# A change to a kernel

A Trainium2 kernel in raw Bass. Each change is traced through the code before it is run; then its result is given, and at the end why.

## The inputs

From the reference program:

~~~python
kernel_name = 'mk_pixart_resid_d1_seqx_r4_e6dc56'
~~~

The reference program's inputs, by name, type and shape:

~~~text
x: float32 [4, 512, 256]
cond_1024: float32 [4, 256]
ctx_1024: float32 [4, 512, 256]
mask_BxS_bf0: bool [4, 512]
mask_BxS2_bf0: bool [4, 512]
L0_xcond_n1_w: float32 [6, 512, 256]
L0_xcond_n1_b: float32 [6, 512]
L0_xcond_n2_w: float32 [6, 512, 256]
L0_xcond_n2_b: float32 [6, 512]
L0_xcond_n3_w: float32 [6, 512, 256]
L0_xcond_n3_b: float32 [6, 512]
L0_xcond_qkv_w: float32 [6, 768, 256]
L0_xcond_so_w: float32 [6, 256, 256]
L0_xcond_cq_w: float32 [6, 256, 256]
L0_xcond_ck_w: float32 [6, 256, 256]
L0_xcond_cv_w: float32 [6, 256, 256]
L0_xcond_co_w: float32 [6, 256, 256]
L0_xcond_f1_w: float32 [6, 1024, 256]
L0_xcond_f1_b: float32 [6, 1024]
L0_xcond_f2_w: float32 [6, 256, 1024]
L0_xcond_f2_b: float32 [6, 256]
L0_ffn_router_w: float32 [256, 8]
L0_ffn_router_b: float32 [8]
L0_ffn_w1: float32 [8, 256, 512]
L0_ffn_b1: float32 [8, 512]
L0_ffn_w2: float32 [8, 512, 256]
L0_ffn_b2: float32 [8, 256]
~~~

## The kernel

This version passes the check below. Parts that the changes do not touch are left out, as marked.

~~~python
from contextlib import ExitStack
import numpy as np
import concourse.bass as bass
from concourse import mybir
F32, BF16, U8, U32 = mybir.dt.float32, mybir.dt.bfloat16, mybir.dt.uint8, mybir.dt.uint32
ALU, ACT, AX = mybir.AluOpType, mybir.ActivationFunctionType, mybir.AxisListType.X
NL, D, H, DFF, HD = 6, 256, 16, 1024, 16
B, S = 4, 512
T = B * S
NE, FE, CAP = 8, 512, 640
P = 128
KD = D // P
TT = S // P
NT = T // P
CT = CAP // P
NJ = 2 * B
EPS = 1e-5
ROW = D + 4
# ... lines 19 to 41 stand in the diff
K_PARTS = (0, 1, 0, 2, 1, 0)
NPROD = len(Q_PARTS)
HALF = 64
BLOCK = NPROD // 2 * HD
FIRST_ROWS = BLOCK + 1
ROWS = HALF + BLOCK + 2
VROW = H * (HD + 1) + HD
FT = DFF // P
CHUNKS_PER_LAYER = 200
DVE_PER_LAYER = 196
EXP_SET = "natural_log_exp_and_others"
class Place:
    def __init__(self):
        self.layer = 0
    def at(self, count, per_layer):
        return count + self.layer * per_layer
    def jobs(self, k, per_job):
        return self.at(k * per_job, NJ * per_job)
def is_cross(k):
    return k % NJ >= B
def head_of(g, i):
    return H // 2 * (i // 2) + 2 * g + i % 2
def first_rows(e):
    return HALF * e
def second_rows(e):
    return HALF * (1 - e)
def run_slots(eng, place, head0, slot):
    head0()
    slot(0, p2=False, p1=True, tail=False, head=True)
    slot(1, p2=True, p1=True, tail=False, head=True)
    with eng.Fori(0, NL - 1) as layer:
        place.layer = layer
        for k in range(2, 2 + NJ):
            slot(k, p2=True, p1=True, tail=True, head=True)
    place.layer = NL - 2
    for k in range(2 + NJ, 2 * NJ):
        slot(k, p2=True, p1=True, tail=True, head=k + 1 < 2 * NJ)
    slot(2 * NJ, p2=True, p1=False, tail=True, head=False)
    slot(2 * NJ + 1, p2=False, p1=False, tail=True, head=False)
def build(nc, a, out):
# ... lines 82 to 222 left out
def layers(nc, a, x, mod, ident, identb, eps, maskrow, rows, acc, s_pad):
    with ExitStack() as ctx:
# ... lines 225 to 263 left out
        ps1 = psum("ps1", 4)
        ps2 = psum("ps2", RING2)
        psv = psum("psv", 1)
        side = psum("side", 1)
        s_wself = sem("wself_loaded")
        s_wcross = sem("wcross_loaded")
        s_wffn = sem("wffn_loaded")
        s_table = sem("tables_loaded")
        s_ctx = sem("context_loaded")
        s_bounce = [sem(f"bounce_written{i}") for i in range(2)]
        s_first = [sem(f"first_rows_loaded{i}") for i in range(2)]
        s_second = [sem(f"second_rows_loaded{i}") for i in range(2)]
        s_mload = [sem(f"shift_loaded{i}") for i in range(2)]
        s_init = sem("stack_ones_set")
        s_vones = sem("v_ones_set")
        s_p1full = sem("scores_ready")
        s_p1free = sem("scores_reduced")
        s_p2full = sem("shifted_ready")
        s_prob = sem("probs_ready")
        s_pv = sem("pv_unit_done")
        s_os = sem("pv_group_copied")
        s_full = sem("chunk_filled")
        s_read = sem("chunk_read")
        s_gelu = sem("gelu_done")
        s_var = sem("variance_ready")
        s_ln = sem("log_ready")
        s_guess = sem("rstd_guess_ready")
        s_xnat = sem("normed_ready")
        s_rot = sem("rope_done")
        s_hi = sem("high_part_ready")
        s_r1 = sem("high_residual_ready")
        s_mid = sem("mid_part_ready")
        s_low = sem("low_part_ready")
        s_mpart = sem("shift_parts_ready")
        s_bias = sem("ffn_bias_added")
        s_dve = sem("dve_step")
        blk = ctx.enter_context(nc.Block())
        FIRST_DMAS = 16 * 6
        SECOND_DMAS = 16 * 4
# ... lines 303 to 312 stand in the diff
                return plan
            def put(*names):
                for name in names:
                    for c, at in enumerate(places[name]):
                        plan[at].append((name, c))
            if tail:
                put("T1", "T2", "O")
            if p1:
# ... lines 321 to 331 stand in the diff
        number, start = {}, {}
        for k in range(-1, 2 * NJ + 2):
            start[k] = len(number)
            for at, names in sorted(slot_chunks(k).items()):
                for name in names:
                    number[(k, *name)] = len(number)
        assert start[2 + NJ] - start[2] == CHUNKS_PER_LAYER
        def wait_filled(eng, place, k, what, c):
            eng.wait_ge(s_full, place.at(number[(k, what, c)] + 1, CHUNKS_PER_LAYER))
        def wait_read(eng, place, k, what, c):
            eng.wait_ge(s_read, place.at(number[(k, what, c)] + 1, CHUNKS_PER_LAYER))
        def cross_before(j):
            return (j // NJ) * B + max(0, j % NJ - B) if j > 0 else 0
        def norm_index(k, what):
            return min(k + 1, 2 * NJ) + (what == "LT" and k + 1 < 2 * NJ) + cross_before(k - 2)
        def norms(place, k, what, add=0):
            return place.at(norm_index(k, what) + add, NJ + B)
        def norm_row(k, what):
            if what == "LT":
                j = k - 2
                return 3 * (j // NJ) + 2, j % B
            j = k + 1
            return 3 * (j // NJ) + (1 if is_cross(j) else 0), j % B
        @blk.sync
        def _(sp):
            place = Place()
            def at_layer(name, k):
                layer = place.layer + k // NJ
                ap = a[name]
                return ap[bass.ds(layer, 1)] if not isinstance(layer, int) else ap[layer:layer + 1]
            def load_self(k):
                for i in range(4):
                    sp.dma_start(wself[:, i, :, :], at_layer("wself", k)[:, i].rearrange("l (k p) o -> p (l k) o", p=P)).then_inc(s_wself, 16)
            def load_cross_ffn(k):
                for i in range(4):
                    sp.dma_start(wcross[:, i, :, :], at_layer("wcross", k)[:, i].rearrange("l (k p) o -> p (l k) o", p=P)).then_inc(s_wcross, 16)
                sp.dma_start(wf1[:, :, :], at_layer("f1T", k).rearrange("l (k p) o -> p (l k) o", p=P)).then_inc(s_wffn, 16)
                sp.dma_start(wf2[:, :, :], at_layer("f2T", k).rearrange("l (k p) o -> p (l k) o", p=P)).then_inc(s_wffn, 16)
                sp.dma_start(f1b[:, :], at_layer("f1b", k).rearrange("l p f -> p (l f)")).then_inc(s_wffn, 16)
                sp.dma_start(f2b[:, :], at_layer("f2b", k).to_broadcast([P, D])).then_inc(s_wffn, 16)
            def shift_rows(k, j, hf):
                wait_read(sp, place, k, "M", hf)
# ... lines 374 to 388 left out
            def load_first(j, hf):
                if j >= 2:
                    sp.wait_ge(s_p2full, place.jobs(j - 2, 64) + 32 * (hf + 1))
                row = j % NJ
# ... lines 393 to 425 left out
            def slot(k, p2, p1, tail, head):
                side_done = place.at(start[k], CHUNKS_PER_LAYER)
                if k % NJ == 2 and p1:
                    sp.wait_ge(s_full, side_done)
                    load_cross_ffn(k)
                if head and is_cross(k + 1):
                    wait_filled(sp, place, k, "HV", 1)
                    b = (k + 1) % B
                    sp.dma_start(ctxT[:, :, :], a["ctxT"].rearrange("(k p) n -> p k n", p=P)[:, :, b * S:(b + 1) * S]).then_inc(s_ctx, 16)
                if k % NJ == 6 and k < NJ:
                    sp.wait_ge(s_full, side_done)
                    load_self(k + NJ)
# ... lines 438 to 441 left out
                if head:
                    write_and_load(k + 1)
                if p1:
                    shift_rows(k, k, 0)
                if head:
                    load_first(k + 1, 1)
                    load_second(k + 1, 1)
                e = k - NJ - 2
# ... lines 450 to 455 left out
        def _(pool):
# ... lines 457 to 467 left out
            def split(k, j, w):
                done = place.jobs(j, 2) + w
                wait_read(pool, place, k, ("HQ", "HK")[w], 1)
# ... lines 471 to 480 left out
                elif j:
# ... lines 482 to 489 left out
            def slot(k, p2, p1, tail, head):
                if head:
                    split(k, k + 1, 0)
                    split(k, k + 1, 1)
                if tail and is_cross(k - 2):
                    j = k - 2
                    tiles = slice(TT * (j % B), TT * (j % B + 1))
                    pool.wait_ge(s_xnat, norms(place, k, "LT", 1))
                    pool.wait_ge(s_wffn, place.at(64 * (j // NJ + 1), 64))
                    nc.gpsimd.tensor_tensor(x[:, tiles, :], x[:, tiles, :], f2b[:, None, :].to_broadcast([P, TT, D]),
# ... lines 500 to 502 left out
        def _(pe):
# ... lines 504 to 509 left out
            def transposes(bank, tiles):
                for i, tile in enumerate(tiles):
# ... lines 512 to 524 left out
            def side_work(k, what, c):
                if what == "T1":
# ... lines 527 to 529 left out
                elif what == "T2":
                    if c == 0:
                        wait_read(pe, place, k, "T1", 2)
                        wait_read(pe, place, k, "T1", 3)
                    transposes(begin(k, what, c), [anat[:, t, c * P:(c + 1) * P] for t in range(TT)])
                elif what == "O":
                    if c == 0:
                        wait_read(pe, place, k, "T2", 0)
                        wait_read(pe, place, k, "T2", 1)
                    w = wcross if is_cross(k - 2) else wself
                    project(begin(k, what, c), w[:, 3], aT, 2 * c, KD)
                elif what in ("HT", "LT"):
# ... lines 542 to 544 left out
                elif what in ("HQ", "HK", "HV"):
                    j = k if what == "HV" else k + 1
                    i = ("HQ", "HK", "HV").index(what)
                    if i == 0 and c == 0:
                        wait_read(pe, place, k, "HT", 0)
                        wait_read(pe, place, k, "HT", 1)
                        pe.wait_ge(s_wcross if is_cross(j) else s_wself, place.at(64 * (j // NJ + 1), 64))
# ... lines 552 to 559 left out
                elif what == "M":
# ... lines 561 to 567 left out
                elif what == "F1":
                    th, cc = divmod(c, 4)
                    if c == 0:
                        wait_read(pe, place, k, "LT", 0)
                        wait_read(pe, place, k, "LT", 1)
                        pe.wait_ge(s_wffn, place.at(64 * ((k - 2) // NJ + 1), 64))
# ... lines 574 to 581 left out
                elif what == "F2":
# ... lines 583 to 625 left out
            def slot(k, p2, p1, tail, head):
                plan = slot_chunks(k)
                for u in range(SLOT_UNITS):
                    if p2:
                        pass2(k - 1, u, 0)
                    if p1:
# ... lines 632 to 635 left out
                    for what, c in plan[2 * u]:
# ... lines 637 to 641 left out
                    elif u == 0 and tail:
# ... lines 643 to 645 left out
                    for what, c in plan[2 * u + 1]:
# ... lines 647 to 649 left out
        def _(act):
# ... lines 651 to 659 left out
            def copy_group(k, j, g):
                if g == 0 and k >= 2:
                    wait_filled(act, place, k, "T1", 3)
                act.wait_ge(s_pv, place.jobs(j, 16) + 4 * g + 4)
                nc.scalar.activation(osum[:, g, :], psv[:, 0, :], ACT.Copy).then_inc(s_os, 1)
            def rstd_guess(k, what):
                act.wait_ge(s_var, norms(place, k, what, 1))
                nc.scalar.activation(lnv[:, :], mv[:, :, 1], ACT.Ln, bias=eps[:, 0:1]).then_inc(s_ln, 1)
                act.wait_ge(s_ln, norms(place, k, what, 1))
                nc.scalar.activation(y0[:, :], lnv[:, :], ACT.Exp, scale=-0.5).then_inc(s_guess, 1)
            def modulate(k, what, c):
# ... lines 671 to 680 left out
                nc.scalar.activation((nT if what == "LT" else xnT)[:, c, :], side[:, 0, :], ACT.Identity, scale=g, bias=be).then_inc(s_read, 1)
            def hi(j, w):
                act.wait_ge(s_rot, place.jobs(j, 4) + 2 * w + 2)
                if j > 0:
                    act.wait_ge(s_bounce[w], place.jobs(j, PART_DMAS))
                nc.scalar.activation(parts[w][:, 0, :, :], rot[:, :, :], ACT.Copy).then_inc(s_hi, 1)
            def mid(j, w):
                act.wait_ge(s_r1, place.jobs(j, 2) + w + 1)
                nc.scalar.activation(parts[w][:, 1, :, :], rot[:, :, :], ACT.Copy).then_inc(s_mid, 1)
            def gelu(k, th):
                wait_read(act, place, k, "F1", 4 * th + 3)
                nc.scalar.activation(hT[th][:, :, :], hT[th][:, :, :], ACT.Gelu).then_inc(s_gelu, 1)
                act.preload_act_table_set(EXP_SET)
            def side_work(k, what, c):
                bank = side[:, 0, :]
                if what in ("HT", "LT"):
                    modulate(k, what, c)
                elif what == "T2":
                    wait_filled(act, place, k, what, c)
                    nc.scalar.activation(aT[:, c, :], bank, ACT.Copy).then_inc(s_read, 1)
                elif what == "HV":
                    wait_filled(act, place, k, what, c)
                    if k >= 2:
                        act.wait_ge(s_pv, place.jobs(k - 1, 16))
                    dst = v[k % 2][:, 2 * c:2 * c + 2, 0:H * (HD + 1)].rearrange("p t (h e) -> p t h e", h=H)[:, :, :, 0:HD]
                    nc.scalar.activation(dst, bank.rearrange("p (t h d) -> p t h d", t=2, h=H), ACT.Copy).then_inc(s_read, 1)
                elif what == "M":
                    j = k - 1 if c == 1 else k
                    wait_filled(act, place, k, what, c)
                    if j > 0:
                        act.wait_ge(s_mload[c], place.jobs(j, 32))
                    nc.scalar.activation(mrow[:, c, :], bank[0:16, :], ACT.Copy).then_inc(s_read, 1)
            def head0():
                rstd_guess(-1, "HT")
                for c in range(2):
                    modulate(-1, "HT", c)
                hi(0, 0)
                mid(0, 0)
                hi(0, 1)
                mid(0, 1)
# ... lines 721 to 727 stand in the diff
                        exp(k - 1, u, 2 * half)
                        exp(k - 1, u, 2 * half + 1)
                    if half == 1:
                        if u == 0 and tail:
                            copy_group(k, k - 2, TT - 1)
                        elif u and p2 and u % TT == 0:
# ... lines 734 to 748 stand in the diff
            place = Place()
            steps = [0]
            def step(ins):
                steps[0] += 1
                ins.then_inc(s_dve, 1)
                return steps[0]
            def wait_step(n):
                dve.wait_ge(s_dve, place.at(n, DVE_PER_LAYER))
            def stats(k, what, t):
                j = k - 2 if what == "LT" else k + 1
                if t == 0:
                    if what == "LT":
                        wait_read(dve, place, k, "O", 1)
                    elif steps[0]:
                        wait_step(steps[0])
                step(nc.vector.bn_stats(st[:, t, :], x[:, TT * (j % B) + t, :]))
            def aggregate(what):
                wait_step(steps[0])
                nc.vector.memset(fence_at[:, :], 0.0)
                for t in range(TT):
                    n = step(nc.vector.bn_aggr(mv[:, t, :], st[:, t, :]))
                wait_step(n)
                nc.vector.tensor_scalar(ve[:, :], mv[:, :, 1], EPS, None, ALU.add).then_inc(s_var, 1)
            def normalise(k, what):
                j = k - 2 if what == "LT" else k + 1
                dve.wait_ge(s_guess, norms(place, k, what, 1))
                wait_step(step(nc.vector.scalar_tensor_tensor(lnv[:, :], y0[:, :], -0.5, y0[:, :], ALU.mult, ALU.mult)))
                wait_step(step(nc.vector.tensor_tensor(lnv[:, :], lnv[:, :], ve[:, :], ALU.mult)))
                wait_step(step(nc.vector.scalar_tensor_tensor(y0[:, :], lnv[:, :], 1.5, y0[:, :], ALU.add, ALU.mult)))
            def normed(k, what, t):
                j = k - 2 if what == "LT" else k + 1
                ins = nc.vector.tensor_scalar(xnat[:, t, :], x[:, TT * (j % B) + t, :], mv[:, t, 0:1], y0[:, t:t + 1],
                                              ALU.subtract, ALU.mult)
                if t == TT - 1:
                    ins.then_inc(s_xnat, 1)
            def maximum(j, n):
                m, t = divmod(n, TT)
                dve.wait_ge(s_p1full, place.jobs(j, PAIRS) + n + 1)
                out_at = negmax[:, m // 4, t, :].rearrange("p (e j) -> p e j", e=2)[:, :, m % 4:m % 4 + 1].rearrange("p e j -> p (e j)")
                nc.vector.tensor_reduce(out_at, ps1[:, 2 * (n % 2):2 * (n % 2) + 2, :], AX, ALU.max,
                                        negate=True).then_inc(s_p1free, 1)
            def shift_parts(j, hf):
                dve.wait_ge(s_p1free, place.jobs(j, PAIRS) + 16 * (hf + 1))
                by_side = lambda ap: ap[:, hf, :, :].rearrange("p t (e j) -> p t e j", e=2)
                wait_step(step(nc.vector.tensor_copy(mpart[:, hf, :, :, 0, :], by_side(negmax))))
                wait_step(step(nc.vector.tensor_tensor(by_side(mres), by_side(negmax), mpart[:, hf, :, :, 0, :], ALU.subtract)))
                nc.vector.tensor_copy(mpart[:, hf, :, :, 1, :], by_side(mres)).then_inc(s_mpart, 1)
            def side_work(k, what, c):
                if what not in ("T1", "HQ", "HK", "O", "F1", "F2"):
                    return
                wait_filled(dve, place, k, what, c)
                bank = side[:, 0, :]
                if what == "T1":
                    heads = bank.rearrange("p (h e) -> p h e", h=H)
                    wait_step(step(nc.vector.reciprocal(recip[:, c, :], heads[:, :, HD])))
                    nc.vector.tensor_tensor(anat[:, c, :].rearrange("p (h d) -> p h d", h=H), heads[:, :, 0:HD],
                                            recip[:, c, :, None].to_broadcast([P, H, HD]), ALU.mult).then_inc(s_read, 1)
                elif what in ("HQ", "HK"):
                    j, w = k + 1, int(what == "HK")
                    if c == 0:
                        if j == 0 and w == 0:
                            dve.wait_ge(s_table, 32)
                        else:
                            dve.wait_ge(s_rot, place.jobs(j, 4) + 2 * w)
                    first, second = (cos, sin) if c == 0 else (sin, cos)
                    nc.vector.tensor_tensor(ropep[:, c, :], bank, first[:, :], ALU.mult)
                    nc.vector.tensor_tensor(ropep[:, 2 + c, :], bank, second[:, :], ALU.mult).then_inc(s_read, 1)
                elif what == "F1":
                    th, cc = divmod(c, 4)
                    for i in range(2):
                        f = 2 * cc + i
                        ins = nc.vector.tensor_scalar(hT[th][:, f, :], bank[:, i * D:(i + 1) * D], f1b[:, f:f + 1], None, ALU.add)
                    ins.then_inc(s_read, 1)
                elif what == "F2":
                    j = k - 2
                    t = TT * (j % B) + c
                    if c == 0:
                        dve.wait_ge(s_bias, place.at(cross_before(j) + 1, B))
                    nc.vector.tensor_tensor(x[:, t, :], x[:, t, :], bank[:, 0:D], ALU.add).then_inc(s_read, 1)
                else:
                    j = k - 2
                    t0 = TT * (j % B) + 2 * c
                    nc.vector.tensor_tensor(x[:, t0:t0 + 2, :], x[:, t0:t0 + 2, :], bank.rearrange("p (t d) -> p t d", t=2),
                                            ALU.add).then_inc(s_read, 1)
            def head0():
                for t in range(TT):
                    stats(-1, "HT", t)
                aggregate("HT")
                normalise(-1, "HT")
                for t in range(TT):
                    normed(-1, "HT", t)
                for what, c in slot_chunks(-1)[0]:
                    side_work(-1, what, c)
                for b in range(2):
                    nc.vector.memset(v[b][:, :, :], 1.0).then_inc(s_vones, 1)
            def slot(k, p2, p1, tail, head):
                if k == 2:
                    steps_at_loop[0] = steps[0]
# ... lines 847 to 875 stand in the diff
            run_slots(dve, place, head0, slot)
def experts(nc, a, x, ident, eps, out, rows, acc, s_pad):
    with ExitStack() as ctx:
        sb = lambda name, shape, dt=F32: ctx.enter_context(nc.sbuf_tensor(name, shape, dt))
        sem = lambda name: ctx.enter_context(nc.semaphore(name))
        xin = sb("xin", [P, NT, D])
        zrow = sb("zrow", [P, NT, ROW])
        zT = sb("zT", [P, KD, T])
        rw = sb("rw", [P, KD, NE])
        rb = sb("rb", [P, NE])
        b2 = sb("b2", [P, NE, D])
        b1 = sb("b1", [P, NE, FE // P])
        token = sb("token", [P, NT], U32)
        w1 = sb("w1", [P, 2, KD, FE])
        w2 = sb("w2", [P, 2, FE // P, D])
        xg = sb("xg", [P, 3, CT, ROW])
        gT = sb("gT", [P, 2, KD, 3 * P])
        hg = sb("hg", [P, 2, FE // P, 3 * P])
        yb = sb("yb", [P, 2, CT, D])
        gate = sb("gate", [P, NE, CT])
        first = sb("first", [P, NE, CT])
        st = sb("est", [P, NT, 6])
        mv = sb("emv", [P, NT, 2])
        lnv = sb("elnv", [P, NT])
        y0 = sb("ey0", [P, NT])
        ve = sb("eve", [P, NT])
        lg = sb("lg", [P, NT, NE])
        pr = sb("pr", [P, NT, NE])
        mx = sb("mx", [P, NT])
        top = sb("top", [P, NT, NE])
        idx = sb("idx", [P, NT, NE], U32)
        idxf = sb("idxf", [P, NT, 2])
        lane = sb("lane", [P, NE])
        spare = sb("spare", [P, 2, NT])
        pick = sb("pick", [P, 2, NT, NE])
        pickb = sb("pickb", [P, NT, NE], BF16)
        upper = sb("upper", [P, P], BF16)
        ones = sb("ones", [P, P], BF16)
        base = sb("base", [P, NT, NE])
        rank = sb("rank", [P, NT, NE])
        tot = sb("tot", [P, NT, NE])
        at = sb("at", [P, 2, NT])
# ... lines 918 to 954 left out
        PARTS = [(e, h) for e in range(NE) for h in range(2)]
        tiles_of = lambda h: range(3) if h == 0 else range(3, CT)
        @blk.sync
        def _(sp):
            x_tiles = a["x"].rearrange("(t p) d -> p t d", p=P)
            for i in range(NT // TT):
                tiles = slice(TT * i, TT * (i + 1))
                sp.dma_start(xin[:, tiles, :], x_tiles[:, tiles, :]).then_inc(s_xin[i], 16)
# ... lines 963 to 972 left out
            for i in range(NT // TT):
                tiles = slice(TT * i, TT * (i + 1))
                sp.wait_ge(s_sum, i + 1)
                sp.dma_start(acc[0:T, :].rearrange("(t p) d -> p t d", p=P)[:, tiles, :], x[:, tiles, :]).then_inc(s_acc, 16)
# ... lines 977 to 1017 left out
        def _(pe):
# ... lines 1019 to 1037 left out
            nc.tensor.matmul(ps[:, 4, 0:NT * NE], ones[:, :], picks, start=True, stop=True).then_inc(s_count, 1)
            pe.wait_ge(s_goal, 1)
            def gather_T(n):
                e, h = PARTS[n]
                if h == 0:
                    pe.wait_ge(s_xg[e % 3], 16 * (e // 3 + 1))
                for k in range(KD):
                    if n:
                        pe.wait_ge(s_gTr, KD * (n - 1) + k + 1)
                    for i, j in enumerate(tiles_of(h)):
                        tr = nc.tensor.transpose(ps[:, k, i * P:(i + 1) * P], xg[:, e % 3, j, k * P:(k + 1) * P], ident[:, :])
                    tr.then_inc(s_gTf, 1)
            def hidden(n):
                e, h = PARTS[n]
                cols = P * len(tiles_of(h))
                pe.wait_ge(s_gTr, KD * (n + 1))
                if h == 0:
                    pe.wait_ge(s_w[e % 2], 32 * (e // 2 + 1))
                for f in range(FTE):
                    if n:
                        pe.wait_ge(s_g, FTE * (n - 1) + f + 1)
                    for k in range(KD):
                        mm = nc.tensor.matmul(ps[:, 2 + f, 0:cols], w1[:, e % 2, k, f * P:(f + 1) * P], gT[:, n % 2, k, 0:cols],
                                              start=(k == 0), stop=(k == KD - 1))
                    mm.then_inc(s_hf, 1)
            def outputs(n):
                e, h = PARTS[n]
                tiles = list(tiles_of(h))
                for i, j in enumerate(tiles):
                    m = 3 * e + j // 2 if h == 0 else 3 * e + 2
                    bank = ps[:, 6 + m % 2, :]
                    col = D * (i % 2)
                    if col == 0 and m >= 2:
                        pe.wait_ge(s_yr, m - 1)
                    for f in range(FTE):
                        if i == 0:
                            pe.wait_ge(s_g, FTE * n + f + 1)
                        mm = nc.tensor.matmul(bank[:, col:col + D], hg[:, n % 2, f, i * P:(i + 1) * P], w2[:, e % 2, f, :],
                                              start=(f == 0), stop=(f == FTE - 1))
                    if i % 2 == 1 or i == len(tiles) - 1:
# ... lines 1078 to 1087 stand in the diff
            act.preload_act_table_set(EXP_SET)
            act.wait_ge(s_var, 1)
            nc.scalar.activation(lnv[:, :], mv[:, :, 1], ACT.Ln, bias=eps[:, 0:1]).then_inc(s_ln, 1)
            act.wait_ge(s_ln, 1)
            nc.scalar.activation(y0[:, :], lnv[:, :], ACT.Exp, scale=-0.5).then_inc(s_guess, 1)
            for n in range(NT // TT * KD):
                tt, k = divmod(n, KD)
                act.wait_ge(s_zTf, n + 1)
                nc.scalar.activation(zT[:, k, tt * S:(tt + 1) * S], ps[:, n % 2, :], ACT.Copy).then_inc(s_zTr, 1)
            act.wait_ge(s_max, 1)
            nc.scalar.activation(pr[:, :, :], lg[:, :, :], ACT.Exp).then_inc(s_exp, 1)
            def gelu(n):
                e, h = PARTS[n]
                cols = P * len(tiles_of(h))
                for f in range(FTE):
                    act.wait_ge(s_hf, FTE * n + f + 1)
                    if f == 0 and n >= 2:
                        act.wait_ge(s_yf, 3 * (n // 2 - 1) + (2 if h == 0 else 3))
                    nc.scalar.activation(hg[:, n % 2, f, 0:cols], ps[:, 2 + f, 0:cols], ACT.Gelu, bias=b1[:, e, f:f + 1]).then_inc(s_g, 1)
            def gated(n):
                e, h = PARTS[n]
                act.wait_ge(s_gate, e + 1)
                for j in tiles_of(h):
                    act.wait_ge(s_yr, 3 * e + j // 2 + 1 if h == 0 else 3 * e + 3)
                    nc.scalar.activation(yb[:, e % 2, j, :], yb[:, e % 2, j, :], ACT.Copy, scale=gate[:, e, j:j + 1]).then_inc(s_yg, 1)
            gelu(0)
            for n in range(len(PARTS)):
                if n + 1 < len(PARTS):
                    gelu(n + 1)
                gated(n)
        @blk.vector
        def _(dve):
            steps = [0]
            def link(ins):
                steps[0] += 1
                ins.then_inc(s_d, 1)
                dve.wait_ge(s_d, steps[0])
            def each(make, n=NT):
                for t in range(n):
                    ins = make(t)
                    if t < n - 1:
                        steps[0] += 1
                        ins.then_inc(s_d, 1)
                link(ins)
            for i in range(NT // TT):
                tiles = slice(TT * i, TT * (i + 1))
                dve.wait_ge(s_xin[i], 16)
                nc.vector.tensor_tensor(x[:, tiles, :], x[:, tiles, :], xin[:, tiles, :], ALU.add).then_inc(s_sum, 1)
# ... lines 1136 to 1171 left out
            link(nc.vector.reciprocal(lnv[:, :], mx[:, :]))
            link(nc.vector.tensor_copy(zrow[:, :, D + 1:D + 2], idxf[:, :, 0:1]))
            link(nc.vector.tensor_tensor(zrow[:, :, D + 2:D + 4], top[:, :, 0:2], lnv[:, :, None].to_broadcast([P, NT, 2]), ALU.mult))
            dve.wait_ge(s_count, 1)
            link(nc.vector.tensor_copy(tot[:, :, :], ps[:, 4, 0:NT * NE].rearrange("p (t e) -> p t e", e=NE)))
            for t in range(1, NT):
                link(nc.vector.tensor_tensor(base[:, t, :], base[:, t - 1, :], tot[:, t - 1, :], ALU.add))
            link(nc.vector.tensor_tensor(rank[:, :, :], base[:, :, :], ps[:, 3, 0:NT * NE].rearrange("p (t e) -> p t e", e=NE), ALU.add))
            link(nc.vector.tensor_tensor(pick[:, :, :, :], pick[:, :, :, :], rank[:, None, :, :].to_broadcast([P, 2, NT, NE]), ALU.mult))
            link(nc.vector.tensor_reduce(at[:, :, :], pick[:, :, :, :], AX, ALU.add))
            link(nc.vector.tensor_scalar(kept[:, :, :], at[:, :, :], float(CAP), None, ALU.is_lt))
            by_pick = idxf[:, :, :].rearrange("p t i -> p i t")
            link(nc.vector.scalar_tensor_tensor(goal[:, :, :], by_pick, float(CAP), at[:, :, :], ALU.mult, ALU.add))
            link(nc.vector.tensor_tensor(goal[:, :, :], goal[:, :, :], spare[:, :, :], ALU.subtract))
            link(nc.vector.tensor_tensor(goal[:, :, :], goal[:, :, :], kept[:, :, :], ALU.mult))
            link(nc.vector.tensor_tensor(goal[:, :, :], goal[:, :, :], spare[:, :, :], ALU.add))
            nc.vector.tensor_copy(goalu[:, :, :], goal[:, :, :]).then_inc(s_goal, 1)
            def gates(e):
                dve.wait_ge(s_xg[e % 3], 16 * (e // 3 + 1))
                g0, g1 = xg[:, e % 3, :, D + 2], xg[:, e % 3, :, D + 3]
                link(nc.vector.tensor_scalar(first[:, e, :], xg[:, e % 3, :, D + 1], float(e), None, ALU.is_equal))
                link(nc.vector.tensor_tensor(gate[:, e, :], g0, first[:, e, :], ALU.mult))
                link(nc.vector.tensor_scalar(first[:, e, :], first[:, e, :], -1.0, 1.0, ALU.mult, ALU.add))
                link(nc.vector.tensor_tensor(first[:, e, :], first[:, e, :], g1, ALU.mult))
                nc.vector.tensor_tensor(gate[:, e, :], gate[:, e, :], first[:, e, :], ALU.add).then_inc(s_gate, 1)
            def read_T(n):
                e, h = PARTS[n]
                cols = P * len(tiles_of(h))
                for k in range(KD):
                    dve.wait_ge(s_gTf, KD * n + k + 1)
                    if k == 0 and n >= 2:
                        dve.wait_ge(s_hf, FTE * (n - 1))
                    nc.vector.tensor_copy(gT[:, n % 2, k, 0:cols], ps[:, k, 0:cols]).then_inc(s_gTr, 1)
            def biased(n):
                e, h = PARTS[n]
                if h == 0 and e >= 2:
                    dve.wait_ge(s_add, 16 * CT * (e - 1))
                for first_tile, count in (((0, 2), (2, 1)) if h == 0 else ((3, 2),)):
                    m = 3 * e + (first_tile // 2 if h == 0 else 2)
                    dve.wait_ge(s_yf, m + 1)
# ... lines 1212 to 1224 stand in the diff
    inv = np.float32(1.0) / np.power(np.float32(10000.0), (np.arange(half, dtype=np.float32) / np.float32(half))).astype(np.float32)
    ang = (np.arange(S, dtype=np.float32)[:, None] * inv.astype(np.float32)).astype(np.float32)
    rows = np.repeat(ang.T, H, axis=0).astype(np.float64)
    return np.cos(rows).astype(np.float32), np.sin(rows).astype(np.float32)
def empty_rows():
    rows = np.zeros((CAP, ROW), np.float32)
    rows[:, D] = (T + np.arange(CAP, dtype=np.uint32)).view(np.float32)
    return rows
def kernel(**inputs):
    import concourse.bacc as bacc
    from concourse.bass_utils import run_bass_kernel_spmd
    g = {n: np.asarray(v) for n, v in inputs.items()}
    w = lambda n: g["L0_xcond_" + n]
    c = np.ascontiguousarray
    T_ = lambda m: m.transpose(0, 2, 1)
    order = np.arange(D).reshape(H, 2, HD // 2).transpose(1, 2, 0).reshape(-1)
    qkv = w("qkv_w")
    inner = np.concatenate([head_of(g, i) * HD + np.arange(HD) for g in range(H // 4) for i in range(4)])
    cos, sin = rope_tables()
    arrays = {
        "x": c(g["x"].reshape(T, D)),
        "condT": c(g["cond_1024"].T),
        "ctxT": c(g["ctx_1024"].reshape(T, D).T),
        "mask": c(g["mask_BxS_bf0"].view(np.uint32)),
        "mask2": c(g["mask_BxS2_bf0"].view(np.uint32)),
        "nwT": c(np.stack([T_(w(f"n{i}_w")) for i in (1, 2, 3)], axis=1).reshape(3 * NL, D, 2 * D)),
        "nb": c(np.stack([w(f"n{i}_b") for i in (1, 2, 3)], axis=1).reshape(3 * NL, 4, P).transpose(2, 0, 1)),
        "wself": c(np.stack([T_(qkv[:, order]), T_(qkv[:, D + order]), T_(qkv[:, 2 * D:]), T_(w("so_w"))[:, inner]], axis=1)),
        "wcross": c(np.stack([T_(w("cq_w")[:, order]), T_(w("ck_w")[:, order]), T_(w("cv_w")), T_(w("co_w"))[:, inner]], axis=1)),
        "f1T": c(T_(w("f1_w"))),
        "f2T": c(T_(w("f2_w"))),
        "f1b": c(w("f1_b").reshape(NL, FT, P).transpose(0, 2, 1)),
        "f2b": c(w("f2_b")),
        "cos": cos,
        "sin": sin,
        "rw": c(g["L0_ffn_router_w"]),
        "rb": c(g["L0_ffn_router_b"].reshape(1, NE)),
        "w1": c(g["L0_ffn_w1"]),
        "b1": c(g["L0_ffn_b1"].reshape(NE, FE // P, P).transpose(2, 0, 1)),
        "w2": c(g["L0_ffn_w2"]),
# ... lines 1265 to 1275 left out
~~~

## The check

Each version is built for the chip and then run in the instruction-level simulator with its race detector on. The run must end, and the outputs must be finite and agree with the reference within bounds. A version can fail by a data race, a semaphore race, a deadlock, NaN or inf, wrong values, a read of memory that it has not written, or a refusal by the build. The simulator fills memory that was never written with NaN and refuses most reads of bytes that still belong to an earlier tile. The race detector takes semaphore waits and drains, with what follows from them, as order. Queue order serves between TensorE's matmuls and transposes, except in the row-tile case below; on another engine it does not order a compute instruction's write after an earlier compute instruction's read, whatever the distance. It also counts as data races, when nothing orders them, two engines on one PSUM bank and 32-partition quadrant, reads included; two matmuls from different row tiles of one tiling mode into one bank and quadrant; and two Pool instructions in which different Q7 cores both read or both write the same 16 partitions, the cores being counted from each operand's start partition. A wait on an engine's compute instruction covers its earlier compute instructions. Most reads of SBUF or PSUM bytes last written under another tensor's name are refused, padding included.

## Change 1, to the kernel above

~~~diff
--- before.py
+++ after.py
@@ -19,23 +19,24 @@
 PAD_DMAS = NE + 1
 RING2 = 2
 PAIRS = 32
-SHORT_PLACES = {
-    "HV": [1, 3], "T1": [2, 4, 5, 7], "HT": [6, 8], "HQ": [9, 10], "HK": [12, 14],
-    "T2": [15, 17], "O": [19, 21],
+SHORT = {
+    "M": [23, 0], "HV": [1, 3], "T1": [2, 4, 6, 8], "HT": [5, 7], "HQ": [9, 11], "HK": [13, 15],
+    "T2": [16, 18], "O": [19, 21], "SPLIT": (13, 15, 19, 21),
+    "LN_NEXT": dict(stats=[22, 22, 23, 23], aggregate=24, guess=25, newton=26, tiles=[27, 27, 28, 28]),
 }
-LONG_PLACES = {
-    "HV": [1, 3], "T1": [2, 4, 5, 7], "HT": [6, 8], "T2": [9, 10], "O": [11, 12], "HQ": [13, 14],
-    "HK": [15, 16], "LT": [17, 18], "F1": [19, 20, 21, 22, 23, 24, 25, 26], "F2": [27, 28, 30, 31],
+SHORT_AFTER_LONG = {
+    "M": [24, 0], "HV": [1, 3], "T1": [2, 4, 6, 8], "HT": [7, 9], "HQ": [10, 12], "HK": [14, 16],
+    "T2": [17, 18], "O": [20, 21], "SPLIT": (14, 16, 20, 22),
+    "LN_HT": dict(stats=[0, 0, 0, 0], aggregate=1, guess=2, newton=3, tiles=[3, 4, 4, 5]),
+    "LN_NEXT": dict(stats=[22, 22, 23, 23], aggregate=24, guess=25, newton=26, tiles=[27, 27, 28, 28]),
 }
-SHORT_SHIFT, LONG_SHIFT = (23, 0), (29, 0)
-NORM_PLACES = {
-    "HT": dict(stats=[0, 0, 1, 1], aggregate=1, newton=3, tiles=[3, 3, 4, 4]),
-    "LT": dict(stats=[12, 12, 12, 12], aggregate=13, newton=15, tiles=[15, 15, 16, 16]),
+LONG = {
+    "M": [29, 0], "HV": [1, 3], "T1": [2, 4, 5, 6], "T2": [7, 8], "O": [9, 10], "HT": [11, 12], "HQ": [13, 14],
+    "HK": [15, 17], "LT": [16, 18], "F1": [19, 20, 21, 22, 23, 24, 25, 26], "F2": [27, 28, 30, 31],
+    "SPLIT": (16, 18, 20, 22), "GELU": (23, 27),
+    "LN_LT": dict(stats=[10, 10, 10, 10], aggregate=11, guess=12, newton=13, tiles=[13, 14, 14, 15]),
 }
-GUESS_PLACES = {"HT": 2, "LT": 14}
-SHORT_SPLIT = (13, 15, 18, 20)
-LONG_SPLIT = (16, 18, 20, 22)
-GELU_PLACES = (23, 27)
+LONG_AFTER_LONG = {**LONG, "LN_HT": dict(stats=[0, 0, 0, 0], aggregate=1, guess=2, newton=3, tiles=[3, 4, 4, 5])}
 SLOT_UNITS = 16
 MASKED = -3.0e38
 Q_PARTS = (0, 0, 1, 0, 1, 2)
@@ -303,10 +304,22 @@
         PART_DMAS = 16 * NPROD
         def is_ffn(k):
             return k >= 2 and is_cross(k - 2)
+        def places_of(k):
+            after_long = k < 2 or is_ffn(k - 1) or k == 2
+            return ((SHORT, SHORT_AFTER_LONG), (LONG, LONG_AFTER_LONG))[is_ffn(k)][after_long]
+        def norm_steps(k):
+            steps, places = [], places_of(k)
+            if "LN_HT" in places and k + 1 < 2 * NJ:
+                steps.append((k, "HT", places["LN_HT"]))
+            if "LN_LT" in places:
+                steps.append((k, "LT", places["LN_LT"]))
+            if "LN_NEXT" in places and "LN_HT" not in places_of(k + 1) and k + 2 < 2 * NJ:
+                steps.append((k + 1, "HT", places["LN_NEXT"]))
+            return steps
         def slot_chunks(k):
             p2, p1 = 1 <= k <= 2 * NJ, k < 2 * NJ
             tail, head = k >= 2, k + 1 < 2 * NJ
-            places = LONG_PLACES if is_ffn(k) else SHORT_PLACES
+            places = places_of(k)
             plan = {i: [] for i in range(2 * SLOT_UNITS)}
             if k == -1:
                 plan[0] = [(w, c) for w in ("HT", "HQ", "HK") for c in range(2)]
@@ -321,11 +334,10 @@
                 put("HV")
             if head:
                 put("HT", "HQ", "HK")
-            shift_places = LONG_SHIFT if is_ffn(k) else SHORT_SHIFT
             if p2:
-                plan[shift_places[1]].append(("M", 1))
+                plan[places["M"][1]].append(("M", 1))
             if p1:
-                plan[shift_places[0]].append(("M", 0))
+                plan[places["M"][0]].append(("M", 0))
             if is_ffn(k):
                 put("LT", "F1", "F2")
             return plan
@@ -721,7 +733,8 @@
             def slot(k, p2, p1, tail, head):
                 plan = slot_chunks(k)
                 ffn = is_ffn(k)
-                splits = LONG_SPLIT if ffn else SHORT_SPLIT
+                places = places_of(k)
+                splits = places["SPLIT"]
                 for at in range(2 * SLOT_UNITS):
                     u, half = divmod(at, 2)
                     if p2:
@@ -734,15 +747,14 @@
                             copy_group(k, k - 1, u // TT - 1)
                     for what, c in plan[at]:
                         side_work(k, what, c)
-                    if head and at == GUESS_PLACES["HT"]:
-                        rstd_guess(k, "HT")
-                    if ffn and at == GUESS_PLACES["LT"]:
-                        rstd_guess(k, "LT")
+                    for of, what, steps in norm_steps(k):
+                        if at == steps["guess"]:
+                            rstd_guess(of, what)
                     if head and at in splits:
                         step, n = divmod(splits.index(at), 2)[::-1]
                         (hi, mid)[step](k + 1, n)
-                    if ffn and at in GELU_PLACES:
-                        gelu(k, GELU_PLACES.index(at))
+                    if ffn and at in places["GELU"]:
+                        gelu(k, places["GELU"].index(at))
             run_slots(act, place, head0, slot)
         @blk.vector
         def _(dve):
@@ -847,29 +859,30 @@
                 if k == 2 + NJ:
                     assert steps[0] - steps_at_loop[0] == DVE_PER_LAYER, steps[0] - steps_at_loop[0]
                 plan = slot_chunks(k)
-                ffn = is_ffn(k)
                 for at in range(2 * SLOT_UNITS):
                     u, half = divmod(at, 2)
-                    if p1:
+                    both = any(what in ("HQ", "HK", "O", "F1", "F2") for what, c in plan[2 * u])
+                    if p1 and half == 0:
                         maximum(k, at)
-                        if at == 17:
-                            shift_parts(k, 0)
+                        if both:
+                            maximum(k, at + 1)
+                    if p1 and half == 1 and not both:
+                        maximum(k, at)
+                    if p1 and at == 16:
+                        shift_parts(k, 0)
                     for what, c in plan[at]:
                         side_work(k, what, c)
-                    for what, wanted in (("HT", head), ("LT", ffn)):
-                        places = NORM_PLACES[what]
-                        if not wanted:
-                            continue
+                    for of, what, norm in norm_steps(k):
                         for t in range(TT):
-                            if at == places["stats"][t]:
-                                stats(k, what, t)
-                        if at == places["aggregate"]:
+                            if at == norm["stats"][t]:
+                                stats(of, what, t)
+                        if at == norm["aggregate"]:
                             aggregate(what)
-                        if at == places["newton"]:
-                            normalise(k, what)
+                        if at == norm["newton"]:
+                            normalise(of, what)
                         for t in range(TT):
-                            if at == places["tiles"][t]:
-                                normed(k, what, t)
+                            if at == norm["tiles"][t]:
+                                normed(of, what, t)
                 if p1:
                     shift_parts(k, 1)
             steps_at_loop = [0]
@@ -1078,10 +1091,12 @@
                         mm.then_inc(s_yf, 1)
             gather_T(0)
             hidden(0)
+            gather_T(1)
             for n in range(len(PARTS)):
                 if n + 1 < len(PARTS):
-                    gather_T(n + 1)
                     hidden(n + 1)
+                if n + 2 < len(PARTS):
+                    gather_T(n + 2)
                 outputs(n)
         @blk.scalar
         def _(act):
@@ -1212,13 +1227,14 @@
                     nc.vector.tensor_tensor(yb[:, e % 2, first_tile:first_tile + count, :],
                                             ps[:, 6 + m % 2, 0:count * D].rearrange("p (t d) -> p t d", t=count),
                                             b2[:, e:e + 1, :].to_broadcast([P, count, D]), ALU.add).then_inc(s_yr, 1)
+            read_T(0)
+            read_T(1)
             gates(0)
-            read_T(0)
             for n in range(len(PARTS)):
-                if n + 1 < len(PARTS):
-                    if n % 2 == 1:
-                        gates((n + 1) // 2)
-                    read_T(n + 1)
+                if n + 2 < len(PARTS):
+                    read_T(n + 2)
+                    if n % 2 == 0:
+                        gates(n // 2 + 1)
                 biased(n)
 def rope_tables():
     half = HD // 2
~~~

### Trace

1. The hunks, in order.
- Constants: place tables become SHORT, SHORT_AFTER_LONG, LONG and LONG_AFTER_LONG. Chunk, split, GELU and norm places move. `LN_NEXT` is new.
- `places_of` and `norm_steps`: the HT norm of slot k+1 may run inside slot k.
- `slot_chunks`: reads `places_of`, M included.
- ACT slot: split, guess and gelu places follow the tables.
- DVE slot: `maximum(k, at+1)` may run early, `shift_parts(k, 0)` moves from 17 to 16, and norm steps follow `norm_steps` (`st`, `mv`, `ve`, `lnv`, `y0`, `xnat`, `x`).
- Experts, PE: `gather_T` runs one part further ahead (`ps` banks 0 and 1, `s_gTr`, `s_gTf`).
- Experts, DVE: `read_T` runs two parts ahead, and `gates` moves.

2. Which slot runs which norm? `is_ffn` holds for 6..9 and 14..17. Slots 0, 1 and 2 have `LN_HT`. Slots 2..5 run `LN_NEXT` for 3..6, because 3, 4 and 5 are SHORT and 6 is LONG. Slots 7, 8, 9 and 10 have `LN_HT`. Slots 10..13 run 11..14. At 15, `k + 1 < 2 * NJ` is false. Each HT norm occurs once, and a loop trip holds eight (2..9), so 196 steps per layer stays.

3. Does `norm_index` still match the order on `s_var`? HT(6), run in slot 5, is 7 + cross_before(4) = 7, and HT(0) to HT(5) plus HT(-1) are the seven before it. LT in slot 6 is 7+1+0 = 8, and runs at 10..15 of slot 6. HT(7) is 8 + cross_before(5) = 9. The counts agree.

4. Can `xnat` be overwritten while TensorE reads it? In SHORT, HT chunks sit at 5 and 7 and the new tiles at 27. DVE has passed `wait_filled` for HQ, whose first matmul follows `wait_read(pe, place, k, "HT", 1)`. In LONG, HT sits at 11 and 12, and HQ 0 at 13 is handled by DVE before `normed` at 13. Both close.

5. `mv`, `ve`, `y0`, `lnv`: `aggregate` begins with `wait_step(steps[0])` on stats queued after the older `normed` reads. ACT waits on `s_var` before writing `lnv` and `y0`, and `normalise` waits on `s_guess`. These are ordered.

6. What does the moved HT `stats` read? In slot k, `stats(k + 1, "HT", t)` has j = k+2, so it reads batch (k+2) % 4. In the same slot the O chunks belong to j = k-2, which is the same batch. For k = 3, j is 5 and 1, both batch 1. O chunk c writes `x[:, t0:t0 + 2, :]` with t0 = 4·1 + 2c: tiles 4,5 at place 19 and 6,7 at place 21. Stats read 4,5 at 22 and 6,7 at 23. The program order is right; the ordering needs proof.

7. Which wait orders O chunk 1's add before the read at 23? The add ends with `.then_inc(s_read, 1)` and is not a `step`. For HT, `stats` with t == 0 executes only `wait_step(steps[0])`; the `wait_read(dve, place, k, "O", 1)` branch belongs to LT. The last `step` before place 22 in slot 3 is the second one in `shift_parts(k, 0)` at 16, since T1 ends at 8 and HQ, HK and O make no steps. That wait covers nothing queued at 21. Before the change, the HT stats ran at place 0 of the next slot, after `shift_parts(k, 1)` had made and waited for steps queued behind the add.

8. Could another wait cover it? `maximum(k, 22)` and `maximum(k, 23)` wait on `s_p1full` for pairs 22 and 23. Two pairs of banks (`2 * (n % 2)`) mean that reuse for pair 23 needs only maximum 21. In SHORT, `plan[20]` is empty, so maximum 21 is issued at 21 before the O add; in SHORT_AFTER_LONG O sits at 20, `both` is true, and it is issued at 20, earlier still. The next use of the `side` bank is M at 23 or 24, last of unit 11 or in unit 12, and DVE does not wait on M. The exact `s_p1free` wait of pass 1 is left out, but bank reuse asks no more than this. Tiles 4,5 are safer: with one `side` bank, O chunk 1 can be filled only after chunk 0 is read, and DVE waits for that fill.

9. Is queue order enough for this read after write? The Trainium skill, on the Vector engine, says that the pipeline flush does not make a same-engine read after write safe, and that a semaphore or an intervening operation was seen to remove the stale read. Here maximum 22, two `bn_stats` and maximum 23 lie between, so stale values are improbable. The detector, however, counts waits and drains as order, and neither covers this add.

10. `maximum` early: where `both` holds, maximum 2u+1 runs before `plan[2u]`'s DVE work. TensorE needs earlier maxima and the earlier `side` read to issue that pair, not `plan[2u]`'s DVE work, so no cycle shows. `shift_parts(k, 0)` at 16 waits for 16·1 maxima, and maximum 16 writes the other half of `negmax`. No fault there.

11. ACT places: HQ is read at 11 and `hi` of w=0 runs at 13; HK is read at 15 and w=1 runs at 19. In LONG, HK ends at 17 and `hi` w=1 is at 20. The guess at 25 follows aggregate 24, and newton at 26 follows it. No circular wait appears.

12. Experts: `read_T(2)` needs `gather_T(2)`, queued after `hidden(1)`, which needs `s_gTr` 4 and gelu(0). `gather_T(2)` needs `read_T(1)`, issued before the loop. `gT` reuse waits `s_hf` at FTE·(n-1), which is `hidden(n - 2)`. `gates` runs for 1..7 at n = 0..12. Reload waits for `xg` are left out. The printed lines give no deadlock.

13. Ranking: the only open place is the DVE read of `x` tiles 2 and 3 of the batch in `stats` at 23, after the O add at 21, on every short slot from slot 2 on. The missing order does not depend on the schedule. The forecast is a data race, with the doubt that the detector may accept a Vector read after write at this distance; values would probably be right in that case.

Verdict before the run: it fails with a data race (chance of passing: 36 in 100).

### Result

The version failed with a data race.

~~~text
RaceCondition: Single-core race (core 0)
READ(x) without proper synchronization with prior op WRITE(x) which is DVE instruction #287, but this READ is only synchronized with DVE instructions through #286.
Prior Instruction I-22694 : DVE TensorTensor wait:S[chunk_filled]>=R[DVE_tmp_22691] out=[dt.float32@x_set+512:[[4096, 128], [1, 512]]] in=[dt.float32@x_set+512:[[4096, 128], [1, 512]], dt.float32@side_set:[[512, 128], [1, 512]]] op=AluOpType.add  update:S[chunk_read]++1
Current Instruction I-22714 : DVE BNStats out=[dt.float32@st_set+12:[[24, 128], [1, 6]]] in=[dt.float32@x_set+512:[[4096, 128], [1, 256]]]  update:S[dve_step]++1
~~~

## Trying a fix

Step 7 found it. Write #287 is O chunk 1's add at `x_set+512`, tiles 2 and 3 of batch 0; the read is `stats(3, "HT", 2)` in slot 2, synchronized through #286. The HT branch needs the `s_read` wait that LT has, for every `LN_NEXT` norm.

~~~diff
--- before.py
+++ after.py
@@ -774,4 +774,6 @@
                     elif steps[0]:
                         wait_step(steps[0])
+                        if "LN_HT" not in places_of(k):
+                            wait_read(dve, place, k - 1, "O", 1)
                 step(nc.vector.bn_stats(st[:, t, :], x[:, TT * (j % B) + t, :]))
             def aggregate(what):
~~~

Norms 3 to 6 and 11 to 14 now wait at place 22 for O chunk 1 of slots 2 to 5 and 10 to 13, already queued by DVE at place 21 or earlier, so no cycle arises and the 196 steps stay. Norms at place 0 keep the waits of `shift_parts`. Later slots and the experts were not reached: the reload of `xg` against the later `gates(0)` rests on left-out lines and is the main doubt. Chance of passing: 76 in 100.

The patched version passed the check.

The pass confirms that the missing `s_read` wait was the fault; the patched version was not run on a chip. The patch cures it: the read now waits for the add. Standing at t = 0, it also holds `stats` of the first two tiles until chunk 1's add, though these lie in chunk 0; a wait before t = 2 would leave them free. The `xg` doubt raised no failure, and the moved `gates` had no run alone.

## Why change 1 failed

The result shows how the detector judges the case: it does not take Vector queue order as ordering a read after an earlier write, even with other instructions between, and a wait for a step queued before the write does not cover the write. Before the change, the steps waited for in `shift_parts(k, 1)` stood behind the add. The Trainium skill reports that one intervening operation removed the measured staleness; four intervene here, so probably only the checker objects.

The trace in hindsight. Step 1 lists GELU among the places that move, but they stay at 23 and 27. Step 7 decided the case, and its reason holds; but it puts all the old HT `stats` at place 0 of the next slot, where only the first two tiles stood, with the other two at place 1. Step 6's arithmetic used slot 3, tiles 4 to 7; the message names the first instance, slot 2, which step 13's "from slot 2 on" includes. Step 8's remark that chunk 0's tiles are safer agrees with the t = 2 read being the one reported. Recounted: 12 norms of 11 steps, plus 32 for T1 and 32 for `shift_parts`, give 196. Step 13's doubt about distance is settled: the detector accepts none here. Step 8 on pass 1 and step 12 on `xg` reloads rested partly on left-out lines; the patched version showed no second fault.

To carry over. When a Vector read is moved earlier past the steps that used to follow its producer, check that some wait before the read can pass only once the producer has finished. It may count the producer's own increment, as the patch does, or that of a later compute instruction in the same queue, as the steps in `shift_parts(k, 1)` did; a wait for a step queued before the producer does not cover it.
